# Ordering the 2:4 selection scratch between consecutive halves in the Vector engine's compare stage of a hand-synchronised conditioning, attention and FFN kernel

A Trainium2 kernel in raw Bass, reviewed for correctness before it was run.

## The reference

~~~python
import numpy as np
import jax
import jax.numpy as jnp
def _softmax(x, axis=-1):
    return jax.nn.softmax(x, axis=axis)
def _gelu(x):
    return jax.nn.gelu(x, approximate=True)
def _silu(x):
    return jax.nn.silu(x)
def _sigmoid(x):
    return jax.nn.sigmoid(x)
def _layernorm(x, axis=-1, eps=1e-05):
    m = jnp.mean(x, axis=axis, keepdims=True)
    v = jnp.var(x, axis=axis, keepdims=True)
    return (x - m) / jnp.sqrt(v + eps)
def _scatter_add(tgt, idx, src, axis=0):
    return tgt.at[idx].add(src)
def _segment_sum(src, seg, n):
    return jax.ops.segment_sum(src, seg, n)
kernel_name = 'mk_adaln_attn_ffn_d1_seqx_r8_1ab20b'
def setup_inputs(seed: int=0):
    np.random.seed(seed)
    _w = jnp.asarray
    def _rec_inputs():
        import jax
        import jax.numpy as jnp
        _rk = jax.random.key(seed)
        x = -7.109e-05 + 0.9999 * jax.random.normal(jax.random.fold_in(_rk, 1), (128, 32, 256), jnp.float32)
        _lenS = 32 - jax.random.randint(jax.random.fold_in(_rk, 7), (128,), 0, max(1, 32 // 4) + 1, jnp.int32)
        _lenS2 = 32 - jax.random.randint(jax.random.fold_in(_rk, 8), (128,), 0, max(1, 32 // 4) + 1, jnp.int32)
        itok_B_1_198 = jax.random.randint(jax.random.fold_in(_rk, 11), (128,), 1, 199, jnp.int32)
        itok_B_0_6 = jax.random.randint(jax.random.fold_in(_rk, 12), (128,), 0, 7, jnp.int32)
        return (x, itok_B_1_198, itok_B_0_6)
    x, itok_B_1_198, itok_B_0_6 = _rec_inputs()
    def _L0_cond_setup():
        import jax, jax.numpy as jnp
        import numpy as np
        B, C, T = (128, 32, 256)
        S, D = (200, 32)
        key = jax.random.key(seed)
        k1, k2, k3 = jax.random.split(key, 3)
        x = jax.random.normal(k1, (B, C, T), dtype=jnp.float32)
        conditions = jax.random.randint(k2, (B,), 0, S, dtype=jnp.int64)
        weights = jax.random.normal(k3, (S, C, D), dtype=jnp.float32) / jnp.sqrt(jnp.float32(C))
        return {'x': x, 'conditions': conditions, 'weights': weights}
    _L0_cond_all = _L0_cond_setup()
    _L0_cond_in = {k: v for k, v in _L0_cond_all.items() if k in ('weights',)}
    del _L0_cond_all
    def _L0_attn_setup():
        import jax, jax.numpy as jnp
        import numpy as np
        B, L, D, H = (4, 512, 256, 16)
        HD = D // H
        EPS = 1e-09
        def phi(x):
            return jax.nn.elu(x) + 1.0
        key = jax.random.key(seed)
        k1, k2, k3 = jax.random.split(key, 3)
        x = jax.random.normal(k1, (B, L, D), dtype=jnp.float32)
        W_qkv = jax.random.normal(k2, (3 * D, D), dtype=jnp.float32) * D ** (-0.5)
        W_out = jax.random.normal(k3, (D, D), dtype=jnp.float32) * D ** (-0.5)
        return {'x': x, 'W_qkv': W_qkv, 'W_out': W_out}
    _L0_attn_all = _L0_attn_setup()
    _L0_attn_in = {k: v for k, v in _L0_attn_all.items() if k in ('W_qkv', 'W_out')}
    del _L0_attn_all
    def _L0_cond2_setup():
        import jax, jax.numpy as jnp
        import numpy as np
        B, T, D_IN, D_OUT = (16, 256, 256, 256)
        N_ADAPTERS, RANK = (8, 16)
        key = jax.random.key(seed)
        k_x, k_w, k_a, k_b, k_s, k_idx = jax.random.split(key, 6)
        x = jax.random.normal(k_x, (B, T, D_IN), dtype=jnp.float32)
        W = jax.random.normal(k_w, (D_OUT, D_IN), dtype=jnp.float32) * (1.0 / np.sqrt(D_IN))
        A = jax.random.normal(k_a, (N_ADAPTERS, RANK, D_IN), dtype=jnp.float32) * 0.02
        Bm = jax.random.normal(k_b, (N_ADAPTERS, D_OUT, RANK), dtype=jnp.float32) * 0.02
        scalings = jnp.ones((N_ADAPTERS,), dtype=jnp.float32)
        adapter_idx = jax.random.randint(k_idx, (B,), 0, N_ADAPTERS, dtype=jnp.int32)
        return {'x': x, 'W': W, 'A': A, 'Bm': Bm, 'scalings': scalings, 'adapter_idx': adapter_idx}
    _L0_cond2_all = _L0_cond2_setup()
    _L0_cond2_in = {k: v for k, v in _L0_cond2_all.items() if k in ('W', 'A', 'Bm', 'scalings')}
    del _L0_cond2_all
    def _L0_ffn_setup():
        import jax, jax.numpy as jnp
        import numpy as np
        def _sparsify_2to4(h):
            B, S, I = h.shape
            g = h.reshape(B, S, I // 4, 4)
            a = jnp.abs(g)
            _, idx = jax.lax.top_k(a, 2)
            pos = jnp.arange(4)
            mask = (pos == idx[..., 0:1]) | (pos == idx[..., 1:2])
            return (g * mask.astype(g.dtype)).reshape(B, S, I)
        key = jax.random.key(seed)
        k1, k2, k3, k4 = jax.random.split(key, 4)
        B, S, H, I = (4, 256, 256, 1024)
        x = jax.random.normal(k1, (B, S, H), dtype=jnp.float32)
        w_gate = jax.random.normal(k2, (H, I), dtype=jnp.float32) / np.sqrt(H)
        w_up = jax.random.normal(k3, (H, I), dtype=jnp.float32) / np.sqrt(H)
        w_down = jax.random.normal(k4, (I, H), dtype=jnp.float32) / np.sqrt(I)
        return {'x': x, 'w_gate': w_gate, 'w_up': w_up, 'w_down': w_down}
    _L0_ffn_all = _L0_ffn_setup()
    _L0_ffn_in = {k: v for k, v in _L0_ffn_all.items() if k in ('w_gate', 'w_up', 'w_down')}
    del _L0_ffn_all
    return {'x': x, 'itok_B_1_198': itok_B_1_198, 'itok_B_0_6': itok_B_0_6, 'L0_cond_weights': _L0_cond_in['weights'], 'L0_attn_W_qkv': _L0_attn_in['W_qkv'], 'L0_attn_W_out': _L0_attn_in['W_out'], 'L0_cond2_W': _L0_cond2_in['W'], 'L0_cond2_A': _L0_cond2_in['A'], 'L0_cond2_Bm': _L0_cond2_in['Bm'], 'L0_cond2_scalings': _L0_cond2_in['scalings'], 'L0_ffn_w_gate': _L0_ffn_in['w_gate'], 'L0_ffn_w_up': _L0_ffn_in['w_up'], 'L0_ffn_w_down': _L0_ffn_in['w_down']}
def reference(x, itok_B_1_198, itok_B_0_6, L0_cond_weights, L0_attn_W_qkv, L0_attn_W_out, L0_cond2_W, L0_cond2_A, L0_cond2_Bm, L0_cond2_scalings, L0_ffn_w_gate, L0_ffn_w_up, L0_ffn_w_down):
    import jax
    import jax.numpy as jnp
    def _L0_cond_ref(x, conditions, weights):
        import jax, jax.numpy as jnp
        import numpy as np
        B, C, T = (128, 32, 256)
        S, D = (200, 32)
        w = weights[conditions]
        return jnp.einsum('bct,bcd->bdt', x, w)
    def _L0_attn_ref(x, W_qkv, W_out):
        import jax, jax.numpy as jnp
        import numpy as np
        B, L, D, H = (4, 512, 256, 16)
        HD = D // H
        EPS = 1e-09
        def phi(x):
            return jax.nn.elu(x) + 1.0
        b, l, d = x.shape
        qkv = x @ W_qkv.T
        q, k, v = jnp.split(qkv, 3, axis=-1)
        q = q.reshape(b, l, H, HD).transpose(0, 2, 1, 3)
        k = k.reshape(b, l, H, HD).transpose(0, 2, 1, 3)
        v = v.reshape(b, l, H, HD).transpose(0, 2, 1, 3)
        q = phi(q)
        k = phi(k)
        kv_cumsum = jnp.cumsum(k * v, axis=2)
        k_cumsum = jnp.cumsum(k, axis=2)
        out = q * kv_cumsum / (q * k_cumsum + EPS)
        out = out.transpose(0, 2, 1, 3).reshape(b, l, d)
        return out @ W_out.T * HD ** (-0.5)
    def _L0_cond2_ref(x, W, A, Bm, scalings, adapter_idx):
        import jax, jax.numpy as jnp
        import numpy as np
        B, T, D_IN, D_OUT = (16, 256, 256, 256)
        N_ADAPTERS, RANK = (8, 16)
        H = jnp.einsum('btd,od->bto', x, W)
        A_b = A[adapter_idx]
        B_b = Bm[adapter_idx]
        s_b = scalings[adapter_idx]
        xa = jnp.einsum('btd,brd->btr', x, A_b)
        delta = jnp.einsum('btr,bor->bto', xa, B_b)
        delta = jax.lax.stop_gradient(delta * s_b[:, None, None])
        return H + delta
    def _L0_ffn_ref(x, w_gate, w_up, w_down):
        import jax, jax.numpy as jnp
        import numpy as np
        def _sparsify_2to4(h):
            B, S, I = h.shape
            g = h.reshape(B, S, I // 4, 4)
            a = jnp.abs(g)
            _, idx = jax.lax.top_k(a, 2)
            pos = jnp.arange(4)
            mask = (pos == idx[..., 0:1]) | (pos == idx[..., 1:2])
            return (g * mask.astype(g.dtype)).reshape(B, S, I)
        h = jax.nn.silu(jnp.einsum('bsh,hi->bsi', x, w_gate)) * jnp.einsum('bsh,hi->bsi', x, w_up)
        h_sparse = _sparsify_2to4(h)
        return jnp.einsum('bsi,ih->bsh', h_sparse, w_down)
    x = x + _L0_attn_ref(_L0_cond_ref(x, itok_B_1_198, L0_cond_weights), L0_attn_W_qkv, L0_attn_W_out)
    x = x + _L0_ffn_ref(_L0_cond2_ref(x, L0_cond2_W, L0_cond2_A, L0_cond2_Bm, L0_cond2_scalings, itok_B_0_6), L0_ffn_w_gate, L0_ffn_w_up, L0_ffn_w_down)
    return x
_drawn_inputs = setup_inputs
def setup_inputs(seed=0):
    import zlib
    import numpy as np
    out = dict(_drawn_inputs(seed))
    spreads = {'L0_cond2_scalings': (1.0, 0.2)}
    factors = {}
    for name, (base, spread) in spreads.items():
        noise = np.random.default_rng([zlib.crc32(name.encode()), seed]).standard_normal(out[name].shape)
        drawn = base * np.exp(spread * noise) if base else spread * noise
        out[name] = jnp.asarray(drawn.astype(out[name].dtype))
    for name, factor in factors.items():
        out[name] = (out[name] * factor).astype(out[name].dtype)
    return out
~~~

## The kernel before

This version failed with a data race:

~~~text
RaceCondition: Single-core race (core 0)
WRITE(beats) without proper synchronization with prior op READ(beats) which is DVE instruction #93, but this WRITE is only synchronized with DVE instructions through #92.
Prior Instruction I-1478 : DVE TensorScalarPtr wait:S[sel_step]>=9 out=[dt.float32@sparse_set:[[4096, 128], [1, 512]]] in=[dt.bfloat16@beats_set:[[2048, 128], [1, 512]], 4, dt.float32@hid_set:[[4096, 128], [1, 512]]] op0=AluOpType.is_ge reverse0=False op1=AluOpType.mult reverse1=False apply_transpose=False is_tensor_scalar_addr=False is_scalar_tensor_tensor=True is_tensor_tensor_scan=False negate_second_output=False  update:S[sparse_made]++1
Current Instruction I-1507 : DVE TensorTensor out=[dt.bfloat16@beats_set:[[2048, 128], [1, 1024]]] in=[dt.float32@mag_set+2048:[[4096, 128], [1, 1024]], dt.float32@mag_set+3072:[[4096, 128], [1, 1024]]] op=AluOpType.is_ge  update:S[sel_step]++1
~~~

~~~python
from contextlib import ExitStack
import concourse.bass as bass
from concourse import mybir
F32 = mybir.dt.float32
F32R = mybir.dt.float32r
BF16 = mybir.dt.bfloat16
I32 = mybir.dt.int32
U32 = mybir.dt.uint32
ALU = mybir.AluOpType
ACT = mybir.ActivationFunctionType
P = 128
ATTN_EPS = 1e-09
def adaln_attn_ffn(
    nc: bass.Bass,
    x_rows: bass.AP,
    x_cols: bass.AP,
    cond_idx: bass.AP,
    adapter_idx: bass.AP,
    cond_w: bass.AP,
    w_qkv: bass.AP,
    w_out: bass.AP,
    w_ada: bass.AP,
    lora_a: bass.AP,
    lora_b: bass.AP,
    lora_scale: bass.AP,
    lora_id: bass.AP,
    w_gate: bass.AP,
    w_up: bass.AP,
    w_down: bass.AP,
    y_cols: bass.AP,
):
    ROWS, T = x_rows.shape
    B = cond_idx.shape[0]
    C = ROWS // B
    NT = 512
    TILES = ROWS // NT
    KH = T // P
    GRP = NT // P
    BPG = P // C
    BPT = NT // C
    MEMB = w_gate.shape[1]
    QB = w_gate.shape[2] // P
    NB = QB * MEMB
    HEAD_SCALE = 16 ** -0.5
    assert KH == 2 and MEMB == 4 and QB == 2 and lora_b.shape[0] == P and B == P
    FRONT = ["cond0", "cond1", "q0", "k0", "q1", "k1", "v0", "v1", "out0", "out1", "xa", "ada0", "ada1"]
    BANK = {"cond0": 0, "cond1": 1, "q0": 0, "k0": 1, "q1": 0, "k1": 1, "v0": 0, "v1": 1,
            "out0": 0, "out1": 1, "xa": 0, "ada0": 1, "ada1": 0}
    FREED = ["cond0", "cond1", "v0", "v1", "out0", "out1", "xa", "ada0", "ada1"]
    NF, NV = len(FRONT), len(FREED)
    def made(t, name):
        return NF * t + FRONT.index(name) + 1
    def freed(t, name):
        return NV * t + FREED.index(name) + 1
    ctx = ExitStack()
    with ctx:
        def sb(name, shape, dt=F32):
            return ctx.enter_context(nc.sbuf_tensor(name, shape, dt))
        def bank(name):
            return ctx.enter_context(nc.psum_tensor(name, [P, NT], F32))
        def sem(name):
            return ctx.enter_context(nc.semaphore(name))
        qkv_hi, qkv_lo = (sb(f"qkv_{s}", [P, KH, 3 * T], F32R) for s in ("hi", "lo"))
        wo_hi, wo_lo = (sb(f"wo_{s}", [P, KH, T], F32R) for s in ("hi", "lo"))
        wa_hi, wa_lo = (sb(f"wa_{s}", [P, KH, T], F32R) for s in ("hi", "lo"))
        la_hi, la_lo = (sb(f"la_{s}", [P, KH, P], F32R) for s in ("hi", "lo"))
        lb_hi, lb_lo = (sb(f"lb_{s}", [P, T], F32R) for s in ("hi", "lo"))
        gate_hi, gate_lo = (sb(f"gate_{s}", [P, KH, MEMB, QB * P], F32R) for s in ("hi", "lo"))
        up_hi, up_lo = (sb(f"up_{s}", [P, KH, MEMB, QB * P], F32R) for s in ("hi", "lo"))
        wd = sb("wd", [P, QB, MEMB, T])
        hid = sb("hid", [P, QB, MEMB, NT])
        sparse = sb("sparse", [P, QB, MEMB, NT])
        raw_gate = hid[:, 0].rearrange("p j n -> p (j n)").rearrange("p (h j q) -> p h j q", h=KH, j=MEMB)
        raw_up = hid[:, 1].rearrange("p j n -> p (j n)").rearrange("p (h j q) -> p h j q", h=KH, j=MEMB)
        raw_s = sparse[:, :].rearrange("p m j n -> p (m j n)")
        at = 0
        raws = []
        for n in (KH * 3 * T, KH * T, KH * T, KH * P, T):
            raws.append(raw_s[:, at:at + n])
            at += n
        raw_qkv, raw_wo, raw_wa, raw_la = (r.rearrange("p (h n) -> p h n", h=KH) for r in raws[:4])
        raw_lb = raws[4]
        xrow = sb("xrow", [P, GRP, T])
        bdiag = sb("bdiag", [P, GRP, P])
        xcol = sb("xcol", [P, KH, NT])
        xc_hi, xc_lo = (sb(f"xc_{s}", [P, KH, NT], F32R) for s in ("hi", "lo"))
        expo = sb("expo", [P, 2, NT])
        phi = sb("phi", [P, 4, NT])
        kvs = sb("kvs", [P, KH, NT])
        kcs = sb("kcs", [P, KH, NT])
        x1 = sb("x1", [P, KH, NT])
        x1_hi, x1_lo = (sb(f"x1_{s}", [P, KH, NT], F32R) for s in ("hi", "lo"))
        xa = sb("xa", [P, NT])
        xa_hi, xa_lo = (sb(f"xa_{s}", [P, NT], F32R) for s in ("hi", "lo"))
        h2_hi, h2_lo = (sb(f"h2_{s}", [P, KH, NT], F32R) for s in ("hi", "lo"))
        silu = sb("silu", [P, 2, NT])
        mag = sb("mag", [P, QB, MEMB, NT])
        beats = sb("beats", [P, 2, 2, NT], BF16)
        inner = sb("inner", [P, 2, NT], BF16)
        wins = sb("wins", [P, NT], BF16)
        x1_held = sb("x1_held", [P, KH, NT])
        y = sb("y", [P, KH, NT])
        carry = sb("carry", [P, NT])
        cidx = sb("cidx", [P, 1], I32)
        aidx = sb("aidx", [P, B], I32)
        lscale = sb("lscale", [P, 1])
        lid = sb("lid", [P, 1])
        lmask = sb("lmask", [P, B])
        gathered = hid[:, 0].rearrange("p j n -> p (j n)")[:, 0:C * C]
        w_sel = nc.dram_tensor("w_sel", (B, C * C), F32).ap()
        gate_ps = [bank(f"gate_ps{n}") for n in range(2)]
        up_ps = [bank(f"up_ps{n}") for n in range(2)]
        down_ps = [bank(f"down_ps{n}") for n in range(KH)]
        front_ps = [bank(f"front_ps{n}") for n in range(2)]
        idx_in = sem("idx_in")
        gather_in = sem("gather_in")
        gather_out = sem("gather_out")
        bdiag_zero = sem("bdiag_zero")
        tables_in = sem("tables_in")
        qkv_in, wproj_in, gate_in, up_in, wd_in = (sem(f"{n}_in") for n in ("qkv", "wproj", "gate", "up", "wd"))
        w_hi_ready = sem("w_hi_ready")
        w_ready = sem("w_ready")
        tables_ready = sem("tables_ready")
        mask_ready = sem("mask_ready")
        xrow_in, bdiag_in, xcol_in = sem("xrow_in"), sem("bdiag_in"), sem("xcol_in")
        front_made = sem("front_made")
        front_freed = sem("front_freed")
        phi_parts = sem("phi_parts")
        phi_made = sem("phi_made")
        xc_hi_made, at_hi_made, x1_hi_made, xa_hi_made, h2_hi_made = (
            sem(f"{n}_hi_made") for n in ("xc", "at", "x1", "xa", "h2"))
        attn_step = [sem(f"attn_step{d}") for d in range(KH)]
        at_ready, x1_ready, xa_ready = sem("at_ready"), sem("x1_ready"), sem("xa_ready")
        gu_made = sem("gu_made")
        silu_made = sem("silu_made")
        hid_made = sem("hid_made")
        mag_made = sem("mag_made")
        sel_step = sem("sel_step")
        sparse_made = sem("sparse_made")
        down_made = sem("down_made")
        y_made = sem("y_made")
        y_stored = sem("y_stored")
        held = sem("held")
        SPLITS = [
            (raw_qkv[:, 0], qkv_hi[:, 0], qkv_lo[:, 0], qkv_in, 16),
            (raw_qkv[:, 1], qkv_hi[:, 1], qkv_lo[:, 1], qkv_in, 16),
            (raw_wo, wo_hi, wo_lo, wproj_in, 64),
            (raw_wa, wa_hi, wa_lo, wproj_in, 64),
            (raw_la, la_hi, la_lo, wproj_in, 64),
            (raw_lb, lb_hi, lb_lo, wproj_in, 64),
            (raw_gate[:, 0], gate_hi[:, 0], gate_lo[:, 0], gate_in, 16),
            (raw_gate[:, 1], gate_hi[:, 1], gate_lo[:, 1], gate_in, 16),
            (raw_up[:, 0], up_hi[:, 0], up_lo[:, 0], up_in, 16),
            (raw_up[:, 1], up_hi[:, 1], up_lo[:, 1], up_in, 16),
        ]
        QKV_SPLIT, PROJ_SPLIT, ALL_SPLIT = 2, 6, len(SPLITS)
        block = ctx.enter_context(nc.Block())
        @block.sync
        def _(sp):
            xrow_v = x_rows.rearrange("(n g p) t -> n p g t", g=GRP, p=P)
            xcol_v = x_cols.rearrange("(h p) (n r) -> n p h r", p=P, r=NT)
            wsel_v = w_sel.rearrange("(n g j) (c d) -> n j c g d", g=GRP, j=BPG, c=C)
            y_v = y_cols.rearrange("(h p) (n r) -> n p h r", p=P, r=NT)
            def load_front(t):
                if not (isinstance(t, int) and t == 0):
                    sp.wait_ge(front_made, made(t - 1, "cond1"))
                sp.dma_start(xrow[:], xrow_v[t]).then_inc(xrow_in, 16)
                for j in range(BPG):
                    sp.dma_start(bdiag[C * j:C * (j + 1), :, C * j:C * (j + 1)], wsel_v[t, j]).then_inc(bdiag_in, 16)
            def load_xcol(t):
                if not (isinstance(t, int) and t == 0):
                    sp.wait_ge(front_freed, freed(t - 1, "out1"))
                sp.dma_start(xcol[:], xcol_v[t]).then_inc(xcol_in, 16)
            def store(i):
                sp.wait_ge(y_made, KH * (i + 1))
                sp.dma_start(y_v[i], y[:]).then_inc(y_stored, 16)
            sp.dma_start(cidx[:], cond_idx).then_inc(idx_in, 16)
            sp.dma_start(xrow[:], xrow_v[0]).then_inc(xrow_in, 16)
            sp.dma_start(raw_qkv, w_qkv.rearrange("(h p) n -> p h n", p=P)).then_inc(qkv_in, 16)
            sp.wait_ge(gather_in, 16)
            sp.dma_start(w_sel, gathered).then_inc(gather_out, 16)
            sp.wait_ge(gather_out, 16)
            sp.wait_ge(bdiag_zero, 1)
            for j in range(BPG):
                sp.dma_start(bdiag[C * j:C * (j + 1), :, C * j:C * (j + 1)], wsel_v[0, j]).then_inc(bdiag_in, 16)
            load_xcol(0)
            sp.dma_start(raw_gate, w_gate.rearrange("(h p) j q -> p h j q", p=P)).then_inc(gate_in, 16)
            sp.dma_start(raw_up, w_up.rearrange("(h p) j q -> p h j q", p=P)).then_inc(up_in, 16)
            sp.dma_start(wd[:], w_down.rearrange("(m p) (j n) -> p m j n", p=P, j=MEMB)).then_inc(wd_in, 16)
            load_front(1)
            load_xcol(1)
            with sp.Fori(1, TILES - 1) as i:
                load_front(i + 1)
                store(i - 1)
                load_xcol(i + 1)
            store(TILES - 2)
            store(TILES - 1)
            sp.wait_ge(y_stored, 16 * TILES)
        @block.gpsimd
        def _(pool):
            nc.gpsimd.memset(bdiag[:], 0.0).then_inc(bdiag_zero, 1)
            pool.wait_ge(idx_in, 16)
            nc.gpsimd.indirect_dma_start(
                out=gathered, out_offset=None, in_=cond_w,
                in_offset=bass.IndirectOffsetOnAxis(ap=cidx[:, 0:1].bitcast(U32), axis=0)).then_inc(gather_in, 16)
            nc.gpsimd.memset(carry[:], 1.0).then_inc(tables_ready, 1)
            pool.wait_ge(tables_ready, 1)
            nc.gpsimd.memset(carry[:].rearrange("p (b l) -> p b l", l=C)[:, :, 0:1], 0.0).then_inc(tables_ready, 1)
        @block.tensor
        def _(pe):
            def split_product(ps, terms, start=True, stop=True):
                for n, (w_hi, w_lo, v_hi, v_lo) in enumerate(terms):
                    nc.tensor.matmul(ps, w_hi, v_lo, start=start and n == 0, stop=False)
                    nc.tensor.matmul(ps, w_lo, v_hi, start=False, stop=False)
                    last = nc.tensor.matmul(ps, w_hi, v_hi, start=False, stop=stop and n == len(terms) - 1)
                return last
            def cond(t):
                pe.wait_ge(xrow_in, 16 * (t + 1))
                pe.wait_ge(bdiag_in, 16 * BPG * (t + 1))
                if not (isinstance(t, int) and t == 0):
                    pe.wait_ge(front_freed, freed(t - 1, "ada1"))
                for h in range(KH):
                    for g in range(GRP):
                        last = nc.tensor.matmul(front_ps[h][:, P * g:P * (g + 1)], xrow[:, g, P * h:P * (h + 1)],
                                                bdiag[:, g, :], start=True, stop=True)
                    last.then_inc(front_made, 1)
            def project(part, d):
                col = T * part + P * d
                bnk = BANK["qkv"[part] + str(d)]
                split_product(front_ps[bnk][:], [
                    (qkv_hi[:, k, col:col + P], qkv_lo[:, k, col:col + P], xc_hi[:, k], xc_lo[:, k])
                    for k in range(KH)]).then_inc(front_made, 1)
            def qk(t):
                pe.wait_ge(front_freed, freed(t, "cond1"))
                project(0, 0)
                project(1, 0)
                pe.wait_ge(phi_parts, 4 * t + 1)
                project(0, 1)
                pe.wait_ge(phi_parts, 4 * t + 2)
                project(1, 1)
            def v(t):
                pe.wait_ge(phi_parts, 4 * t + 3)
                project(2, 0)
                pe.wait_ge(phi_parts, 4 * t + 4)
                project(2, 1)
            def out_proj(t):
                pe.wait_ge(at_ready, KH * (t + 1))
                for h in range(KH):
                    split_product(front_ps[BANK[f"out{h}"]][:], [
                        (wo_hi[:, k, P * h:P * (h + 1)], wo_lo[:, k, P * h:P * (h + 1)], xc_hi[:, k], xc_lo[:, k])
                        for k in range(KH)]).then_inc(front_made, 1)
            def lora_in(t):
                pe.wait_ge(x1_ready, KH * (t + 1))
                split_product(front_ps[BANK["xa"]][:], [
                    (la_hi[:, k], la_lo[:, k], x1_hi[:, k], x1_lo[:, k]) for k in range(KH)]).then_inc(front_made, 1)
            def adapted(t):
                for h in range(KH):
                    cols = slice(P * h, P * (h + 1))
                    ps = front_ps[BANK[f"ada{h}"]][:]
                    if h:
                        pe.wait_ge(xa_ready, t + 1)
                    split_product(ps, [(wa_hi[:, k, cols], wa_lo[:, k, cols], x1_hi[:, k], x1_lo[:, k])
                                       for k in range(KH)], stop=False)
                    if not h:
                        pe.wait_ge(xa_ready, t + 1)
                    split_product(ps, [(lb_hi[:, cols], lb_lo[:, cols], xa_hi[:], xa_lo[:])],
                                  start=False).then_inc(front_made, 1)
            def gate_up(i, b, first=False):
                m, j = divmod(b, MEMB)
                cols = slice(P * m, P * (m + 1))
                if not (first and b < 2):
                    pe.wait_ge(silu_made, NB * i + b - 1)
                split_product(gate_ps[b % 2][:], [
                    (gate_hi[:, k, j, cols], gate_lo[:, k, j, cols], h2_hi[:, k], h2_lo[:, k])
                    for k in range(KH)]).then_inc(gu_made, 1)
                if not (first and b < 2):
                    pe.wait_ge(hid_made, NB * i + b - 1)
                split_product(up_ps[b % 2][:], [
                    (up_hi[:, k, j, cols], up_lo[:, k, j, cols], h2_hi[:, k], h2_lo[:, k])
                    for k in range(KH)]).then_inc(gu_made, 1)
            def down(i, m):
                if m == 0:
                    pe.wait_ge(y_made, KH * i)
                for j in range(MEMB):
                    pe.wait_ge(sparse_made, NB * i + MEMB * m + j + 1)
                    for h in range(KH):
                        last = nc.tensor.matmul(down_ps[h][:], wd[:, m, j, P * h:P * (h + 1)], sparse[:, m, j],
                                                start=(m == 0 and j == 0), stop=(m == QB - 1 and j == MEMB - 1))
                    last.then_inc(down_made, 1)
            def step(i, first=False, last=False):
                if not last:
                    cond(i + 1)
                if not first:
                    down(i - 1, 0)
                pe.wait_ge(front_freed, freed(i, "ada1"))
                gate_up(i, 0, first)
                if not last:
                    qk(i + 1)
                gate_up(i, 1, first)
                if not last:
                    v(i + 1)
                if not first:
                    down(i - 1, 1)
                for b in (2, 3, 4, 5):
                    gate_up(i, b, first)
                if not last:
                    out_proj(i + 1)
                gate_up(i, 6, first)
                if not last:
                    lora_in(i + 1)
                gate_up(i, 7, first)
                if not last:
                    adapted(i + 1)
            cond(0)
            pe.wait_ge(w_ready, QKV_SPLIT)
            qk(0)
            v(0)
            pe.wait_ge(w_ready, PROJ_SPLIT)
            out_proj(0)
            lora_in(0)
            adapted(0)
            pe.wait_ge(w_ready, ALL_SPLIT)
            step(0, first=True)
            pe.wait_ge(wd_in, 16)
            with pe.Fori(1, TILES - 1) as i:
                step(i)
            step(TILES - 1, last=True)
            down(TILES - 1, 0)
            down(TILES - 1, 1)
        @block.scalar
        def _(act):
            def split_weight(n):
                raw, hi, _, arrived, count = SPLITS[n]
                act.wait_ge(arrived, count)
                nc.scalar.copy(hi[:] if len(hi.shape) < 3 else hi[:, :], raw).then_inc(w_hi_ready, 1)
            def cond_hi(t):
                for h in range(KH):
                    act.wait_ge(front_made, made(t, f"cond{h}"))
                    nc.scalar.copy(xc_hi[:, h], front_ps[h][:]).then_inc(xc_hi_made, 1)
            def phi_terms(t, s):
                ps = front_ps[s % 2][:]
                act.wait_ge(front_made, made(t, FRONT[2 + s]))
                if s >= 2:
                    act.wait_ge(phi_made, 4 * t + s - 1)
                elif not (isinstance(t, int) and t == 0):
                    act.wait_ge(phi_made, 4 * t + s - 1)
                nc.scalar.activation(expo[:, s % 2], ps, ACT.Exp)
                if s == 0 and not (isinstance(t, int) and t == 0):
                    act.wait_ge(at_ready, KH * t)
                nc.scalar.activation(phi[:, s], ps, ACT.Relu).then_inc(phi_parts, 1)
            def attn_hi(t, d):
                act.wait_ge(attn_step[d], 7 * (t + 1))
                act.wait_ge(front_made, made(t, "v1"))
                nc.scalar.copy(xc_hi[:, d], kvs[:, d]).then_inc(at_hi_made, 1)
            def x1_hi_part(t, h):
                act.wait_ge(front_freed, freed(t, f"out{h}"))
                nc.scalar.copy(x1_hi[:, h], x1[:, h]).then_inc(x1_hi_made, 1)
            def xa_hi_part(t):
                act.wait_ge(front_freed, freed(t, "xa"))
                nc.scalar.copy(xa_hi[:], xa[:]).then_inc(xa_hi_made, 1)
            def h2_hi_part(t, h):
                act.wait_ge(front_made, made(t, f"ada{h}"))
                nc.scalar.copy(h2_hi[:, h], front_ps[BANK[f"ada{h}"]][:]).then_inc(h2_hi_made, 1)
            def silu_gate(i, b, first=False):
                act.wait_ge(gu_made, 2 * (NB * i + b) + 1)
                if not (first and b < 2):
                    act.wait_ge(hid_made, NB * i + b - 1)
                nc.scalar.activation(silu[:, b % 2], gate_ps[b % 2][:], ACT.Silu).then_inc(silu_made, 1)
            def magnitude(i, b):
                m, j = divmod(b, MEMB)
                act.wait_ge(hid_made, NB * i + b + 1)
                nc.scalar.activation(mag[:, m, j], hid[:, m, j], ACT.Abs).then_inc(mag_made, 1)
            def hold_x1(i):
                act.wait_ge(y_made, KH * i)
                nc.scalar.copy(x1_held[:], x1[:]).then_inc(held, 1)
            def step(i, first=False, last=False):
                t = i + 1
                if not last:
                    cond_hi(t)
                silu_gate(i, 0, first)
                magnitude(i, 0)
                if not last:
                    for s in range(4):
                        phi_terms(t, s)
                silu_gate(i, 1, first)
                magnitude(i, 1)
                hold_x1(i)
                silu_gate(i, 2, first)
                magnitude(i, 2)
                if not last:
                    attn_hi(t, 0)
                silu_gate(i, 3, first)
                magnitude(i, 3)
                silu_gate(i, 4, first)
                magnitude(i, 4)
                if not last:
                    attn_hi(t, 1)
                silu_gate(i, 5, first)
                magnitude(i, 5)
                if not last:
                    x1_hi_part(t, 0)
                    x1_hi_part(t, 1)
                silu_gate(i, 6, first)
                magnitude(i, 6)
                if not last:
                    xa_hi_part(t)
                silu_gate(i, 7, first)
                magnitude(i, 7)
                if not last:
                    h2_hi_part(t, 0)
                    h2_hi_part(t, 1)
            act.dma_start(raw_wo, w_out.rearrange("(h p) n -> p h n", p=P)).then_inc(wproj_in, 16)
            act.dma_start(raw_wa, w_ada.rearrange("(h p) n -> p h n", p=P)).then_inc(wproj_in, 16)
            act.dma_start(raw_la, lora_a.rearrange("(h p) n -> p h n", p=P)).then_inc(wproj_in, 16)
            act.dma_start(raw_lb, lora_b).then_inc(wproj_in, 16)
            act.dma_start(aidx[:], adapter_idx.to_broadcast([P, B])).then_inc(tables_in, 16)
            act.dma_start(lscale[:], lora_scale).then_inc(tables_in, 16)
            act.dma_start(lid[:], lora_id).then_inc(tables_in, 16)
            for n in range(PROJ_SPLIT):
                split_weight(n)
            cond_hi(0)
            for s in range(4):
                phi_terms(0, s)
            for n in range(PROJ_SPLIT, ALL_SPLIT):
                split_weight(n)
            attn_hi(0, 0)
            attn_hi(0, 1)
            x1_hi_part(0, 0)
            x1_hi_part(0, 1)
            xa_hi_part(0)
            h2_hi_part(0, 0)
            h2_hi_part(0, 1)
            step(0, first=True)
            with act.Fori(1, TILES - 1) as i:
                step(i)
            step(TILES - 1, last=True)
        @block.vector
        def _(dve):
            def f32(ap):
                return ap.bitcast(F32)
            def split_weight(n):
                raw, hi, lo, _, _ = SPLITS[n]
                dve.wait_ge(w_hi_ready, n + 1)
                nc.vector.tensor_tensor(lo[:, :], raw, f32(hi[:, :]), ALU.subtract).then_inc(w_ready, 1)
            def cond_lo(t):
                for h in range(KH):
                    dve.wait_ge(xc_hi_made, KH * t + h + 1)
                    nc.vector.tensor_tensor(xc_lo[:, h], front_ps[h][:], f32(xc_hi[:, h]),
                                            ALU.subtract).then_inc(front_freed, 1)
            def phi_sum(t, s):
                dve.wait_ge(phi_parts, 4 * t + s + 1)
                nc.vector.scalar_tensor_tensor(phi[:, s], expo[:, s % 2], 1.0, phi[:, s],
                                               ALU.min, ALU.add).then_inc(phi_made, 1)
            def kv_scan(t, d):
                dve.wait_ge(phi_made, 4 * t + 2 * d + 2)
                nc.vector.tensor_tensor_scan(kcs[:, d], carry[:], phi[:, 2 * d + 1], 0.0,
                                             ALU.mult, ALU.add).then_inc(attn_step[d], 1)
                dve.wait_ge(front_made, made(t, f"v{d}"))
                nc.vector.tensor_tensor(kvs[:, d], phi[:, 2 * d + 1], front_ps[d][:],
                                        ALU.mult).then_inc(front_freed, 1)
                dve.wait_ge(front_freed, freed(t, f"v{d}"))
                nc.vector.tensor_tensor_scan(kvs[:, d], carry[:], kvs[:, d], 0.0,
                                             ALU.mult, ALU.add).then_inc(attn_step[d], 1)
            def ratio_terms(t, d):
                dve.wait_ge(attn_step[d], 7 * t + 1)
                nc.vector.tensor_tensor(kcs[:, d], phi[:, 2 * d], kcs[:, d], ALU.mult).then_inc(attn_step[d], 1)
                dve.wait_ge(attn_step[d], 7 * t + 2)
                nc.vector.tensor_tensor(kvs[:, d], phi[:, 2 * d], kvs[:, d], ALU.mult).then_inc(attn_step[d], 1)
                dve.wait_ge(attn_step[d], 7 * t + 3)
                nc.vector.tensor_scalar(kcs[:, d], kcs[:, d], ATTN_EPS, None, ALU.add).then_inc(attn_step[d], 1)
            def invert(t, d):
                dve.wait_ge(attn_step[d], 7 * t + 5)
                nc.vector.reciprocal(kcs[:, d], kcs[:, d]).then_inc(attn_step[d], 1)
            def ratio(t, d):
                dve.wait_ge(attn_step[d], 7 * t + 6)
                nc.vector.tensor_tensor(kvs[:, d], kvs[:, d], kcs[:, d], ALU.mult).then_inc(attn_step[d], 1)
            def attn_lo(t, d):
                dve.wait_ge(at_hi_made, KH * t + d + 1)
                nc.vector.tensor_tensor(xc_lo[:, d], kvs[:, d], f32(xc_hi[:, d]), ALU.subtract).then_inc(at_ready, 1)
            def residual(t, h):
                dve.wait_ge(xcol_in, 16 * (t + 1))
                dve.wait_ge(front_made, made(t, f"out{h}"))
                if not (isinstance(t, int) and t == 0):
                    dve.wait_ge(held, t)
                nc.vector.scalar_tensor_tensor(x1[:, h], front_ps[BANK[f"out{h}"]][:], HEAD_SCALE, xcol[:, h],
                                               ALU.mult, ALU.add).then_inc(front_freed, 1)
            def x1_lo_part(t, h):
                dve.wait_ge(x1_hi_made, KH * t + h + 1)
                nc.vector.tensor_tensor(x1_lo[:, h], x1[:, h], f32(x1_hi[:, h]), ALU.subtract).then_inc(x1_ready, 1)
            def mask_lora(t):
                dve.wait_ge(front_made, made(t, "xa"))
                own = lmask[:, bass.ds(t * BPT, BPT)].unsqueeze(2).to_broadcast([P, BPT, C])
                nc.vector.tensor_tensor(xa[:].rearrange("p (b l) -> p b l", l=C),
                                        front_ps[BANK["xa"]][:].rearrange("p (b l) -> p b l", l=C),
                                        own, ALU.mult).then_inc(front_freed, 1)
            def xa_lo_part(t):
                dve.wait_ge(xa_hi_made, t + 1)
                nc.vector.tensor_tensor(xa_lo[:], xa[:], f32(xa_hi[:]), ALU.subtract).then_inc(xa_ready, 1)
            def h2_lo_part(t, h):
                dve.wait_ge(h2_hi_made, KH * t + h + 1)
                nc.vector.tensor_tensor(h2_lo[:, h], front_ps[BANK[f"ada{h}"]][:], f32(h2_hi[:, h]),
                                        ALU.subtract).then_inc(front_freed, 1)
            def hidden(i, b):
                m, j = divmod(b, MEMB)
                dve.wait_ge(silu_made, NB * i + b + 1)
                dve.wait_ge(gu_made, 2 * (NB * i + b) + 2)
                nc.vector.tensor_tensor(hid[:, m, j], silu[:, b % 2], up_ps[b % 2][:], ALU.mult).then_inc(hid_made, 1)
            SEL = 9
            def select_compare(i, m):
                base = SEL * (QB * i + m)
                dve.wait_ge(mag_made, NB * i + MEMB * (m + 1))
                pairs = mag[:, m].rearrange("p (a b) n -> p a b n", b=2)
                nc.vector.tensor_tensor(inner[:], pairs[:, :, 0], pairs[:, :, 1], ALU.is_ge).then_inc(sel_step, 1)
                nc.vector.tensor_tensor(beats[:, 0], mag[:, m, 0:2], mag[:, m, 2:4], ALU.is_ge).then_inc(sel_step, 1)
                nc.vector.tensor_tensor(beats[:, 1, 0], mag[:, m, 0], mag[:, m, 3], ALU.is_ge).then_inc(sel_step, 1)
                nc.vector.tensor_tensor(beats[:, 1, 1], mag[:, m, 1], mag[:, m, 2], ALU.is_ge).then_inc(sel_step, 1)
                return base
            def select_count(i, m):
                base = SEL * (QB * i + m)
                dve.wait_ge(sel_step, base + 1)
                nc.vector.tensor_scalar(inner[:], inner[:], 3.0, None, ALU.mult).then_inc(sel_step, 1)
                dve.wait_ge(sel_step, base + 4)
                nc.vector.tensor_tensor(beats[:, 0], beats[:, 0], beats[:, 1], ALU.add).then_inc(sel_step, 1)
                dve.wait_ge(sel_step, base + 6)
                nc.vector.tensor_tensor(wins[:], beats[:, 0, 0], beats[:, 0, 1], ALU.add).then_inc(sel_step, 1)
            def select_rank(i, m):
                base = SEL * (QB * i + m)
                both = wins[:].unsqueeze(1).to_broadcast([P, 2, NT])
                dve.wait_ge(sel_step, base + 7)
                nc.vector.tensor_tensor(beats[:, 0], both, inner[:], ALU.add).then_inc(sel_step, 1)
                nc.vector.tensor_tensor(beats[:, 1], both, inner[:], ALU.subtract).then_inc(sel_step, 1)
            def select_keep(i, m, first=False):
                base = SEL * (QB * i + m)
                if not first:
                    dve.wait_ge(down_made, NB * (i - 1) + MEMB * (m + 1))
                dve.wait_ge(sel_step, base + 9)
                for j, (rank, bound, op) in enumerate([
                        (beats[:, 0, 0], 4.0, ALU.is_ge), (beats[:, 1, 0], 1.0, ALU.is_ge),
                        (beats[:, 1, 1], 0.0, ALU.is_le), (beats[:, 0, 1], 3.0, ALU.is_le)]):
                    nc.vector.scalar_tensor_tensor(sparse[:, m, j], rank, bound, hid[:, m, j],
                                                   op, ALU.mult).then_inc(sparse_made, 1)
            def result(i):
                for h in range(KH):
                    dve.wait_ge(down_made, NB * (i + 1))
                    dve.wait_ge(held, i + 1)
                    if not (isinstance(i, int) and i == 0):
                        dve.wait_ge(y_stored, 16 * i)
                    nc.vector.tensor_tensor(y[:, h], down_ps[h][:], x1_held[:, h], ALU.add).then_inc(y_made, 1)
            def step(i, first=False, last=False):
                t = i + 1
                if not last:
                    cond_lo(t)
                if not first:
                    select_compare(i - 1, 1)
                hidden(i, 0)
                if not first:
                    select_count(i - 1, 1)
                if not last:
                    phi_sum(t, 0)
                    phi_sum(t, 1)
                if not first:
                    select_rank(i - 1, 1)
                if not last:
                    phi_sum(t, 2)
                    phi_sum(t, 3)
                hidden(i, 1)
                if not first:
                    select_keep(i - 1, 1)
                if not last:
                    kv_scan(t, 0)
                    kv_scan(t, 1)
                    ratio_terms(t, 0)
                    invert(t, 0)
                if not first:
                    result(i - 1)
                hidden(i, 2)
                if not last:
                    ratio(t, 0)
                    ratio_terms(t, 1)
                    attn_lo(t, 0)
                hidden(i, 3)
                if not last:
                    invert(t, 1)
                hidden(i, 4)
                if not last:
                    ratio(t, 1)
                select_compare(i, 0)
                hidden(i, 5)
                if not last:
                    attn_lo(t, 1)
                select_count(i, 0)
                if not last:
                    residual(t, 0)
                    residual(t, 1)
                    x1_lo_part(t, 0)
                hidden(i, 6)
                if not last:
                    x1_lo_part(t, 1)
                select_rank(i, 0)
                if not last:
                    mask_lora(t)
                hidden(i, 7)
                if not last:
                    xa_lo_part(t)
                    h2_lo_part(t, 0)
                    h2_lo_part(t, 1)
                select_keep(i, 0, first)
            dve.wait_ge(tables_in, 48)
            nc.vector.tensor_scalar(lmask[:], aidx[:], lid[:], lscale[:], ALU.is_equal,
                                    ALU.mult).then_inc(mask_ready, 1)
            for n in range(PROJ_SPLIT):
                split_weight(n)
            cond_lo(0)
            for s in range(4):
                phi_sum(0, s)
            dve.wait_ge(tables_ready, 2)
            kv_scan(0, 0)
            kv_scan(0, 1)
            ratio_terms(0, 0)
            invert(0, 0)
            ratio(0, 0)
            ratio_terms(0, 1)
            attn_lo(0, 0)
            invert(0, 1)
            ratio(0, 1)
            attn_lo(0, 1)
            for n in range(PROJ_SPLIT, ALL_SPLIT):
                split_weight(n)
            residual(0, 0)
            residual(0, 1)
            x1_lo_part(0, 0)
            x1_lo_part(0, 1)
            dve.wait_ge(mask_ready, 1)
            mask_lora(0)
            xa_lo_part(0)
            h2_lo_part(0, 0)
            h2_lo_part(0, 1)
            step(0, first=True)
            with dve.Fori(1, TILES - 1) as i:
                step(i)
            step(TILES - 1, last=True)
            select_compare(TILES - 1, 1)
            select_count(TILES - 1, 1)
            select_rank(TILES - 1, 1)
            select_keep(TILES - 1, 1)
            result(TILES - 1)
def kernel(**inputs):
    import numpy as _np
    import concourse.bacc as _bacc
    from concourse.bass_utils import run_bass_kernel_spmd as _run
    g = {k: _np.asarray(v) for k, v in inputs.items()}
    x = g["x"]
    B, C, T = x.shape
    rows = x.reshape(B * C, T)
    NA, RANK, _ = g["L0_cond2_A"].shape
    S = g["L0_cond_weights"].shape[0]
    GATE = g["L0_ffn_w_gate"].shape
    def members(w):
        return w.reshape(GATE[0], GATE[1] // 4, 4).transpose(0, 2, 1)
    arrays = {
        "x_rows": rows,
        "x_cols": rows.T,
        "cond_idx": g["itok_B_1_198"].reshape(B, 1),
        "adapter_idx": g["itok_B_0_6"].reshape(1, B),
        "cond_w": g["L0_cond_weights"].reshape(S, C * C),
        "w_qkv": g["L0_attn_W_qkv"].T,
        "w_out": g["L0_attn_W_out"].T,
        "w_ada": g["L0_cond2_W"].T,
        "lora_a": g["L0_cond2_A"].reshape(NA * RANK, T).T,
        "lora_b": g["L0_cond2_Bm"].transpose(0, 2, 1).reshape(NA * RANK, T),
        "lora_scale": _np.repeat(g["L0_cond2_scalings"], RANK).reshape(NA * RANK, 1),
        "lora_id": _np.repeat(_np.arange(NA, dtype=_np.float32), RANK).reshape(NA * RANK, 1),
        "w_gate": members(g["L0_ffn_w_gate"]),
        "w_up": members(g["L0_ffn_w_up"]),
        "w_down": g["L0_ffn_w_down"].reshape(GATE[1] // 4, 4 * T),
    }
    nc = _bacc.Bacc("TRN2", target_bir_lowering=False, num_devices=1)
    arrays = {f"in_{k}": _np.ascontiguousarray(v) for k, v in arrays.items()}
    args = [nc.dram_tensor(k, v.shape, mybir.dt.from_np(v.dtype), kind="ExternalInput").ap()
            for k, v in arrays.items()]
    args.append(nc.dram_tensor("out_y", (T, B * C), F32, kind="ExternalOutput").ap())
    adaln_attn_ffn(nc, *args)
    r = _run(nc, [arrays], core_ids=[0])
    return r.results[0]["out_y"].T.reshape(B, C, T)
~~~

## The change

The selection stage keeps the two largest magnitudes of every four hidden values, using small bf16 scratch tiles (`inner`, `beats`, `wins`) shared by both halves of every row tile. The previous version let a new half's compares overwrite `beats` with no semaphore between them and the preceding half's keep instructions. The compare stage now waits on `sparse_made` until the preceding half's four keeps have completed. The very first half has no predecessor and skips the wait.

~~~diff
--- before.py
+++ after.py
@@ -508,8 +508,10 @@
             SEL = 9
             def select_compare(i, m):
                 base = SEL * (QB * i + m)
                 dve.wait_ge(mag_made, NB * i + MEMB * (m + 1))
+                if not (isinstance(i, int) and i == 0 and m == 0):
+                    dve.wait_ge(sparse_made, NB * i + MEMB * m)
                 pairs = mag[:, m].rearrange("p (a b) n -> p a b n", b=2)
                 nc.vector.tensor_tensor(inner[:], pairs[:, :, 0], pairs[:, :, 1], ALU.is_ge).then_inc(sel_step, 1)
                 nc.vector.tensor_tensor(beats[:, 0], mag[:, m, 0:2], mag[:, m, 2:4], ALU.is_ge).then_inc(sel_step, 1)
                 nc.vector.tensor_tensor(beats[:, 1, 0], mag[:, m, 0], mag[:, m, 3], ALU.is_ge).then_inc(sel_step, 1)
~~~

## The check

The check is the build for the chip, then a run in the instruction-level simulator with its race detector on. The run must end, and the outputs must be finite and agree with the reference within bounds. The ways it can end:

A. it passes
B. a data race: two accesses to the same memory (SBUF, PSUM or DRAM) that nothing orders, a PSUM bank conflict among them
C. a semaphore race: a wait that different increments can meet, or an increment or clear that is not ordered with a wait and can change what the wait sees
D. deadlock or hang: instructions wait on each other for ever, whether the build finds the cycle, the simulator stops, or the run times out
E. NaN or inf turns up in an output or on the way
F. wrong values: finite, but they differ from the reference by more than the check allows
G. a read of memory that was never written or still holds another tile's data, or an access out of bounds
H. the build refuses the kernel: no space, an operand or instruction that the hardware rules do not allow, or a check of the builder such as low-precision accumulation
I. the chip stops the program with an error

## The review, before the run

**The reported race.** `select_keep(0, 0)` reads `beats`, and `select_compare(0, 1)` rewrites it on the same engine. The tool counts program order on DVE as no ordering. The new line is `dve.wait_ge(sparse_made, NB * i + MEMB * m)`.
- With NB = 8 and MEMB = 4, each `select_keep` adds 4.
- Half (i, 0) needs 8i, which is every keep of tile i-1. Half (i, 1) needs 8i+4, which adds `select_keep(i, 0)`.
- `select_compare(0, 1)` therefore waits for 4, `select_compare(1, 0)` for 8, and the epilogue's `select_compare(7, 1)` for 60. Each is exactly the total left by the preceding keep.

**Can the wait hang?** Every increment it needs comes earlier on DVE. `select_keep(i-1, 0)` ends step i-1, and `select_keep(i-1, 1)` precedes `select_compare(i, 0)` inside step i. In the loop `i` is a register expression, so `isinstance` is false and the wait is emitted. Skipping it for (0, 0) is right.

**The rest of the scratch.**
- The wait covers the DVE prefix through the last keep, so rewriting `inner`, `beats` and later `wins` is ordered behind `select_rank` and `select_keep`.
- Inside a half the `sel_step` waits are base+1, 4, 6, 7 and 9. They match four compares, one scale, two adds and two rank writes.

**Hazards first reached from tile 1 on.**
- `hid[:, 0]`: `hidden(i, 0)` follows `select_keep(i-1, 0)`, now directly and also through `down(i-1, 0)`. `hid[:, 1]`: `gate_up(i, 4)` follows `down(i-1, 1)`, which waits for all keeps.
- `mag`: ACT waits on `hid_made` for tile i, and that hidden is issued after the previous compare of the same half.
- `sparse`: the `down_made` wait is NB(i-1)+4(m+1), exactly the earlier `down` of that half. For `select_keep(0, 1)` it evaluates to 0.
- `down_ps`: `result` waits for `down_made` 8(i+1), and the next `down(…, 0)` waits for `y_made`.
- `x1_held`: `hold_x1(i)` waits for `y_made` 2i, `result(i-1)` waits for `held` i, and `residual(i+1)` waits for `held` i+1. There is no cycle, because the last PE work of step i that `result(i-1)` waits for is `down(i-1, 1)`, which PE reaches before `gate_up(i, 2)`.
- `y`: store and `result` alternate through `y_stored`.
- `xcol`, `xrow` and `bdiag`: each reload waits for its last reader.
- `phi`, `kcs` and `kvs`: there are seven `attn_step` increments per tile and d. Reuse is covered by `at_ready`, `at_hi_made` and the `phi_made` prefix.

**PSUM.** There are eight full banks: two each for gate, up, down and front. Where ACT and DVE both read the same contents of a bank they are ordered, since `cond_lo` and `h2_lo` wait for the ACT copy. `down_ps` accumulates alone in its bank, so no other `start=True` clears its written bits (the Trainium skill, "PSUM — Partial Sum Buffer").

**Selection algebra.** W is the sum of the four cross-pair compares.
- The tests are W+3r01 ≥ 4, W-3r01 ≥ 1, W-3r23 ≤ 0 and W+3r23 ≤ 3.
- Both values of r01 and r23 give top two, with ties to the lower index, as `top_k` does.
- All values are small integers and exact in bf16.

**Layout and maths.** `members` and the `w_down` reshape agree on group and member. The carry mask restarts the scan every 32 columns. The factor 0.25, the LoRA mask and the output transpose match the reference.

**Uninitialised reads and build.** `bdiag` is zeroed before its block loads, and every other tile is written before it is read. The diff adds only a wait of a form used throughout, and the earlier version had already built and reached the loop.

**Least trusted.** Selection near ties: a last-bit difference between the second and third magnitudes swaps an element. The hi/lo split products keep this rare, and one swap moves an output by roughly 0.01. After that come the cross-step waits in steps 1 to 7, since the previous run stopped in step 1.

Chances: A 84%, B 6%, C 1%, D 2%, E 1%, F 4%, G 1%, H 1%, I 0%.

Forecast: A

## The result

The version passed the check.

## Why

**What the earlier run fixes.** The earlier report names the pair. The prior read of `beats` waits on `S[sel_step]>=9`, which is base+9 with base 0, so it is the first keep of half (0, 0). The new write takes `mag_set+2048` and `mag_set+3072`, which is half m = 1. It is the compare into `beats[:, 0]` in `select_compare(0, 1)`, first issued in step 1.

**Why the old order stopped at #92.** The DVE prologue holds 43 instructions: 1 mask, 6 splits, 2 `cond_lo`, 4 `phi_sum`, 18 attention, 4 splits, and 8 from `residual` to `h2_lo_part`. `step(0)` adds 49 before `select_keep`, so `h2_lo_part(1, 1)` is #92 and the first keep is #93.

PE's `cond(2)` waits for `freed(t - 1, "ada1")`, which is #92. ACT's `cond_hi(2)` follows, and DVE's `cond_lo(2)` waits on ACT. That loop through three engines brings DVE its own progress up to #92 and no further.

**What the new wait adds.** `dve.wait_ge(sparse_made, NB * i + MEMB * m)` asks for 4 at half (0, 1), and `select_keep(0, 0)` raises exactly 4. At half (7, 1) it asks for 60, the sum of fifteen halves. Every increment it needs is earlier on DVE, so the wait can always be met.

**Slips (not run).**
- One less, 3 at half (0, 1), leaves the fourth keep uncovered. It reads `beats[:, 0, 1]`, which the second compare writes, so the same kind of race returns.
- One more, or `MEMB * (m + 1)`, asks for a keep of the same half. That keep stands later on DVE than the wait, so DVE would stop for ever.
- Without the guard the first half would wait for 0, which is met at once. `hold_x1(0)` already waits for `y_made` 0 in this passing version.

**The halves with m = 0.** From tile 1 on, PE runs `down(i - 1, 1)`, which waits for every keep of tile i-1, before `gate_up(i, 2, first)`. `hidden(i, 2)` waits on that product and precedes `select_compare(i, 0)`. By this chain the new wait adds nothing there. It matters for m = 1, the epilogue included: there `mag_made` 64 carries DVE's progress only through `hidden(7, 7)`, which precedes the keeps.

**Other scratch.** `inner` was last read by `select_rank`, which is before #92 in the first case. `wins` is rewritten only in `select_count`, behind the new wait. This agrees with the report, which names `beats` and not `inner`.

**Later trips.** The earlier run ended in step 1, so only this pass covers the rest of the loop. `sparse` reuse rests on the `down_made` wait in `select_keep`. `down_ps` reuse rests on `pe.wait_ge(y_made, KH * i)`. `x1_held` rests on `held` and `y_made` in both directions. The selection rule is right because all ranks are small integers, exact in bf16, and the four tests break ties toward the lower index.

**Not settled.** One passing run does not show the numerical margin, nor how many near ties came out differently from the reference. The earlier run had no m = 0 wait, but it ended before `select_compare(1, 0)`, so that wait's being redundant is read from the code.

## On a chip

The Trainium skill, "ScalarE: Activation LUTs", gives the chip's `exp` table a 400-ULP budget and a measured error of up to 165 ULP. The code feeds such results through a hard top-two choice, so near ties may fall differently on a chip than in the reference. Nothing shown is a chip run, so neither that effect nor whether the earlier unordered overwrite would have done harm there is known.

## The review in hindsight

The forecast was right. The deciding step was the count "`select_compare(0, 1)` therefore waits for 4, `select_compare(1, 0)` for 8, and the epilogue's `select_compare(7, 1)` for 60", joined to the check that every increment comes earlier on DVE. That closes both the reported race and a hang on the new wait. The walk through reuse from tile 1 on was also needed, because the earlier run had stopped in step 1.

Two things are weaker. The statement that "one swap moves an output by roughly 0.01" is given with no derivation, and no run supports the figure. The review also did not use the report's "only synchronized with DVE instructions through #92". Counting to that instruction shows where the old ordering came from. Tracing the waits in the same way for the halves with m = 0 shows that they were already ordered through `down(i - 1, 1)`.

## What to carry to other kernels

When one engine reuses scratch, look for a wait that covers the last reader of the old contents, even if reader and writer are on that engine. The earlier run was refused for exactly such an overwrite, and the Trainium skill, "VectorE: DVE Perf Modes", says program order between consecutive instructions there does not make a read after a write safe either. When a wait is added on an engine's own semaphore, check that the value is at least the count that the last reader's increment brings it to and at most the increments issued before that point, at the first trip, inside the loop and in the epilogue. Here the two bounds are equal. A wait that is too low leaves the last reader uncovered, and one that is too high waits on an instruction behind itself.
